# A change to a kernel

A Trainium2 kernel in raw Bass. Each change is traced through the code before it is run; then its result is given, and at the end why.

## The inputs

From the reference program:

~~~python
kernel_name = 'mk_adj_preln_d1_adj_r2_b2a7dd'
_drawn_inputs = setup_inputs
def setup_inputs(seed: int=0):
    np.random.seed(seed)
    _w = jnp.asarray
    def _rec_inputs():
        import jax
        import jax.numpy as jnp
        _gk = jax.random.key(seed)
        x = 7.22e-05 + 1 * jax.random.normal(jax.random.fold_in(_gk, 1), (4096, 512), jnp.float32)
        _a = jax.random.bernoulli(jax.random.fold_in(_gk, 2), 0.00195312, (4096, 4096))
        _a = jnp.logical_or(_a, jnp.swapaxes(_a, -1, -2))
        _a = jnp.logical_or(_a, jnp.eye(4096, dtype=bool))
        _af = _a.astype(jnp.float32)
        adj = _af
        return (x, adj)
    x, adj = _rec_inputs()
    def _L0_gnn_setup():
        import jax, jax.numpy as jnp
        import numpy as np
        N = 4096
        D = 512
        key = jax.random.key(seed)
        ks = jax.random.split(key, 13)
        w_scale = 1.0 / np.sqrt(D)
        inp = {'query': jax.random.normal(ks[0], (N, D), dtype=jnp.float32), 'key': jax.random.normal(ks[1], (N, D), dtype=jnp.float32), 'value': jax.random.normal(ks[2], (N, D), dtype=jnp.float32), 'adj_matrix': jax.random.randint(ks[3], (N, N), 0, 2).astype(jnp.float32), 'Wq': jax.random.normal(ks[4], (D, D), dtype=jnp.float32) * w_scale, 'bq': jax.random.normal(ks[5], (D,), dtype=jnp.float32) * 0.01, 'Wk': jax.random.normal(ks[6], (D, D), dtype=jnp.float32) * w_scale, 'bk': jax.random.normal(ks[7], (D,), dtype=jnp.float32) * 0.01, 'Wv': jax.random.normal(ks[8], (D, D), dtype=jnp.float32) * w_scale, 'bv': jax.random.normal(ks[9], (D,), dtype=jnp.float32) * 0.01, 'Wm': jax.random.normal(ks[10], (D, D), dtype=jnp.float32) * w_scale, 'bm': jax.random.normal(ks[11], (D,), dtype=jnp.float32) * 0.01}
        return inp
    _L0_gnn_all = _L0_gnn_setup()
    _L0_gnn_in = {k: v for k, v in _L0_gnn_all.items() if k in ('key', 'value', 'Wq', 'bq', 'Wk', 'bk', 'Wv', 'bv', 'Wm', 'bm')}
    del _L0_gnn_all
    return {'x': x, 'adj': adj, 'L0_gnn_key': _L0_gnn_in['key'], 'L0_gnn_value': _L0_gnn_in['value'], 'L0_gnn_Wq': _L0_gnn_in['Wq'], 'L0_gnn_bq': _L0_gnn_in['bq'], 'L0_gnn_Wk': _L0_gnn_in['Wk'], 'L0_gnn_bk': _L0_gnn_in['bk'], 'L0_gnn_Wv': _L0_gnn_in['Wv'], 'L0_gnn_bv': _L0_gnn_in['bv'], 'L0_gnn_Wm': _L0_gnn_in['Wm'], 'L0_gnn_bm': _L0_gnn_in['bm']}
def setup_inputs(seed=0):
    import zlib
    import numpy as np
    out = dict(_drawn_inputs(seed))
    spreads = {}
    factors = {'L0_gnn_bq': 64.0, 'L0_gnn_bk': 64.0, 'L0_gnn_bv': 6.089, 'L0_gnn_bm': 5.69}
    for name, (base, spread) in spreads.items():
        noise = np.random.default_rng([zlib.crc32(name.encode()), seed]).standard_normal(out[name].shape)
        drawn = base * np.exp(spread * noise) if base else spread * noise
        out[name] = jnp.asarray(drawn.astype(out[name].dtype))
    for name, factor in factors.items():
        out[name] = (out[name] * factor).astype(out[name].dtype)
    return out
~~~

## The kernel

This version passes the check below. Parts that the changes do not touch are left out, as marked.

~~~python
import concourse.bass as bass
from concourse import mybir
from contextlib import ExitStack
def adjacency_attention(nc, x, adj, key, value, Wq, bq, Wk, bk, Wv, bv, Wm, bm, out):
    fp32 = mybir.dt.float32
    fp16 = mybir.dt.float16
    bf16 = mybir.dt.bfloat16
    i32 = mybir.dt.int32
    ALU = mybir.AluOpType
    ACT = mybir.ActivationFunctionType
    X = mybir.AxisListType.X
    P = 128
# ... lines 13 to 18 left out
    PAIRS = 4
    BLK = 2 * PAIRS
    SB = N // (BLK * P)
    UNITS = SB * G * PAIRS
    SPAN = G * PAIRS
# ... lines 24 to 35 left out
    assert ROOT == 64.0 and ND == 4 and G == 4 and VC == 8 and N == SB * BLK * P
# ... lines 37 to 42 left out
    with ctx:
# ... lines 44 to 50 left out
        qT = sb("qT", [P, PAIRS, OPS, 2, 2, P], fp16)
        qrow = sb("qrow", [P, BLK, D])
        Oacc = sb("Oacc", [P, BLK, D])
# ... lines 54 to 77 left out
        kq = sb("kq", [P, 2])
        ounit = sb("ounit", [P, 1])
        cst = sb("cst", [P, 1])
        mhalf, half = sb("mhalf", [P, 1]), sb("half", [P, 1])
        hscale, eps = sb("hscale", [P, 1]), sb("eps", [P, 1])
        bn = sb("bn", [P, 2, 6])
        mv = sb("mv", [P, 2, 2])
        rstd = sb("rstd", [P, 2, 3])
        cvec = sb("cvec", [P, BLK, 3])
        qst = sb("qst", [P, BLK, 5])
        unit = sb("unit", [P, 2 * BLK])
        per = sb("per", [P, 2 * BLK])
        rs = sb("rs", [P, 2 * BLK, 3])
        mrun, nb = sb("mrun", [P, BLK, G]), sb("nb", [P, BLK, G])
        ps, corr = sb("ps", [P, BLK, G]), sb("corr", [P, BLK, G])
        lsum = sb("lsum", [P, BLK, G])
        rcp = sb("rcp", [P, 2, 2])
        kd = nc.dram_tensor("k_pieces", (G, OPS, P, 4 * CW), fp16, kind="Internal").ap()
        vd = nc.dram_tensor("v_chunks", (G * VC, P, 2 * D), fp16, kind="Internal").ap()
        def bank(name):
            return ctx.enter_context(nc.psum_tensor(name, [P, 512], fp32))
        Sb, Sc, Se = bank("Sb"), bank("Sc"), bank("Se")
        O = [bank("O0"), bank("O1")]
        Mb = [bank("M0"), bank("M1")]
        XB = bank("XB")
        BANK_OF = {1: Sb, 6: Sb, 7: Sb, 2: Sc, 4: Sc, 5: Se, 3: Se}
        A_BANKS = [Sb, Sc, Se, O[0]]
        ones = vin[0:1, 0, 0:P]
        oflat = Oacc[:, :, :].rearrange("p b d -> p (b d)")
        Wq_sb = oflat[:, 0:2048].rearrange("p (k d) -> p k d", k=ND)
        Wk_sb = oflat[:, 2048:4096].rearrange("p (k d) -> p k d", k=ND)
        vflat = Vb[:, :, :, :].rearrange("p v h d -> p (v h d)").bitcast(fp32)
        Wm_sb = vflat[:, 0:2048].rearrange("p (k d) -> p k d", k=ND)
        Wv_sb = vflat[:, 2048:4096].rearrange("p (k d) -> p k d", k=ND)
        WmT = pT[:, :, :, :, :].rearrange("p s h m n -> p (s h m n)").bitcast(fp32).rearrange("p (k d) -> p k d", k=ND)
        reps = ph[:, :, :, :, :].rearrange("p s t h d -> p (s t h d)").bitcast(fp32)
        def rep(i):
            return reps[:, i * ND * P:(i + 1) * ND * P].rearrange("p (k n) -> p k n", k=ND)
        bqrep, bkrep, bvrep = rep(0), rep(1), rep(2)
        kflat = Kb[:, :, :, :, :, :].rearrange("p o s h c n -> p (o s h c n)").bitcast(fp32)
        qflat = qrow[:, :, :].rearrange("p b d -> p (b d)")
        qTflat = qT[:, :, :, :, :, :].rearrange("p r o h c n -> p (r o h c n)").bitcast(fp32)
        zt = [Zb[:, t, :, :].rearrange("p i n -> p (i n)") for t in range(2)]
        K_TILE = [zt[0], zt[1], qflat[:, 0:2048], qflat[:, 2048:4096],
                  kflat[:, 0:2048], kflat[:, 2048:4096], kflat[:, 4096:6144], qTflat[:, 0:2048]]
        V_ORDER = [2, 3, 4, 5, 6, 7, 0, 1]
        v_slots = [oflat[:, 0:2048], oflat[:, 2048:4096], pT[:, :, :, :, :].rearrange("p s h m n -> p (s h m n)").bitcast(fp32)]
        V_TILE = [v_slots[s] for s in (0, 1, 2, 0, 1, 0, 1, 0)]
        V_AFTER = [None, None, None, 0, 1, 3, 4, 5]
        V_BY_ACT, V_BY_DVE = [2, 0, 4, 6, 7], [1, 3, 5]
        K0C = oflat.rearrange("p (t s d) -> p t s d", t=4, s=4)
        KT_BANKS = [O[0], O[1], XB]
        a_scrap = drop[:, :].bitcast(bf16)
        d_scrap = kin[:, :, :].rearrange("p t d -> p (t d)").bitcast(bf16)
        vout = xr[:, :].bitcast(fp16).rearrange("p (h d) -> p h d", h=2)
        JOBS = [("Q", 0), ("Q", 1)]
        EARLY, END = {}, {}
        def add_job(where, it, job):
            where[it] = len(JOBS)
            JOBS.append(job)
        add_job(END, 0, ("Q", 2))
        add_job(END, 1, ("Q", 3))
        for b in range(1, SB):
            for r in range(PAIRS):
                add_job(EARLY, SPAN * (b - 1) + 13 + r, ("Q", b * PAIRS + r))
        JOB_AT = {job: n for n, job in enumerate(JOBS)}
        def job_rows(n):
            kk = (2 * JOBS[n][1]) % BLK
            return qrow[:, kk, :], qrow[:, kk + 1, :]
        KJOBS = [(g, t) for g in range(1, G) for t in range(4)]
        NK = len(KJOBS)
        KJ_AT = {2: [0, 1], 3: [2, 3]}
        for m in range(4, NK):
            KJ_AT[m] = [m]
        ROUNDS = [(0, 2), (2, 4), (4, 6), (6, 7)]
        NR = len(ROUNDS)
        AT_ONE = {1: [(0, 0)], 2: [(0, 1)], 4: [(0, 2)], 5: [(0, 3)]}
        AT_TWO = {0: [(0, 0)], 1: [(0, 1)], 2: [(0, 2)], 3: [(0, 3), (1, 0)], 4: [(1, 1)], 5: [(1, 2)], 6: [(1, 3)]}
        def rounds_at(it, at):
            jobs = KJ_AT.get(it, [])
# ... lines 158 to 167 stand in the diff
            return kin[:, :, :]
        kstage = qh[:, :, :, :].rearrange("p o h d -> p (o h d)").rearrange("p (o h c n) -> p o h c n", o=OPS, h=2, c=2)
        FIRST_IN, FIRST_THROUGH = 6, 4
        IN_AT = {0: [6, 7]}
        THROUGH_AT = {0: [4, 5], 1: [6, 7]}
        for b in range(1, SB):
            for k in range(BLK):
                IN_AT[SPAN * (b - 1) + 4 + k] = [b * BLK + k]
                THROUGH_AT[SPAN * (b - 1) + 5 + k] = [b * BLK + k]
        def out_block(n, i):
            if 0 <= n < UNITS and (n // PAIRS) % G == G - 1:
                return n // SPAN * BLK + 2 * (n % PAIRS) + i
            return None
        LAST = UNITS + 4
        AUX = [("prep", k) for k in range(FIRST_THROUGH)]
        for it in range(LAST):
            if out_block(it - 3, 0) is not None:
                AUX.append(("out", out_block(it - 3, 0)))
            AUX += [("prep", k) for k in THROUGH_AT.get(it, [])]
            if out_block(it - 3, 1) is not None:
                AUX.append(("out", out_block(it - 3, 1)))
        A_PREP = {k: a for a, (w, k) in enumerate(AUX) if w == "prep"}
        A_OUT = {k: a for a, (w, k) in enumerate(AUX) if w == "out"}
        V_CONV = {it: [VC + 2 * (it - 2), VC + 1 + 2 * (it - 2)] for it in range(2, 14)}
        w_in = [sem(f"w_in{k}") for k in range(ND)]
        m_in, wv_in, bm_in, b_in = sem("m_in"), sem("wv_in"), sem("bm_in"), sem("b_in")
        kt_in = [sem(f"kt_in{g}") for g in range(8)]
        vt_in = [sem(f"vt_in{g}") for g in range(8)]
        x_in = [sem(f"x_in{s}") for s in range(2)]
        x2_in = sem("x2_in")
        stored = [sem(f"stored{s}") for s in range(2)]
        adj_in = [sem(f"adj_in{i}") for i in range(2)]
        pT_in = [sem(f"pT_in{k}") for k in range(4)]
        k_in = [sem(f"k_in{o}") for o in range(OPS)]
        kd_out = [sem(f"kd_out{o}") for o in range(OPS)]
        v_in = [sem(f"v_in{s}") for s in range(VS)]
        vd0_out, vd_out = sem("vd0_out"), sem("vd_out")
        vin_in = [sem(f"vin_in{k}") for k in range(2)]
        kin_in = [sem(f"kin_in{k}") for k in range(3)]
        kc, kx_mm, kx_hi, kx_lo, kj_out = sem("kc"), sem("kx_mm"), sem("kx_hi"), sem("kx_lo"), sem("kj_out")
        ho_in = sem("ho_in")
        j_out = [sem(f"j_out{h}") for h in range(2)]
        kt_mm, kt_hi, kt_lo, comb0 = sem("kt_mm"), sem("kt_hi"), sem("kt_lo"), sem("comb0")
        ident_ready, reps_ready = sem("ident_ready"), sem("reps_ready")
        start_mm, start_hi, start_act, start_dve = sem("start_mm"), sem("start_hi"), sem("start_act"), sem("start_dve")
        w_rows = sem("w_rows")
        ksq_a, ksq_d, vsq_a, vsq_d = sem("ksq_a"), sem("ksq_d"), sem("vsq_a"), sem("vsq_d")
        part_max, gm_flat, gm_max, gm_root, gm_all = (sem("part_max"), sem("gm_flat"), sem("gm_max"),
                                                      sem("gm_root"), sem("gm_all"))
        a_small, b_small, k_small, v_small = sem("a_small"), sem("b_small"), sem("k_small"), sem("v_small")
        ounit_ready, gmw = sem("ounit_ready"), sem("gmw")
        v0_hi, v0_lo, v_hi, v_lo = sem("v0_hi"), sem("v0_lo"), sem("v_hi"), sem("v_lo")
        bn_ready, stats_ready, rstd_step, rstd_ready = sem("bn_ready"), sem("stats_ready"), sem("rstd_step"), sem("rstd_ready")
        relu_seen = sem("relu_seen")
        xn_ready, row_hi, h_lo, o_lo, dotted = sem("xn_ready"), sem("row_hi"), sem("h_lo"), sem("o_lo"), sem("dotted")
        proj, m_free = sem("proj"), sem("m_free")
        q_max, q_chain, u_chain, q_scaled = sem("q_max"), sem("q_chain"), sem("u_chain"), sem("q_scaled")
        comb, j_hi, j_lo_p = sem("comb"), sem("j_hi"), sem("j_lo_p")
        prod, pv = sem("prod"), sem("pv")
        snap, cadd, masked, absd, dropd, maxd, nbd = (sem("snap"), sem("cadd"), sem("masked"), sem("absd"),
                                                      sem("dropd"), sem("maxd"), sem("nbd"))
        expd, p_hi, p_lo, lsumd, oacc, rcpd, xr_ready, res = (sem("expd"), sem("p_hi"), sem("p_lo"), sem("lsumd"),
                                                              sem("oacc"), sem("rcpd"), sem("xr_ready"), sem("res"))
        def wait(eng, s, v):
            if v > 0:
                eng.wait_ge(s, v)
        def prod_n(n, p):
            return OPS * n + ORDER.index(p) + 1
        def v_turn(q):
            return sum(1 for k in range(VC, q + 1) if k % VS == q % VS)
        def is_unit(n):
            return 0 <= n < UNITS
        def group(n):
            return (n // PAIRS) % G
        def blk16(n, i):
            return (n // SPAN * BLK + 2 * (n % PAIRS) + i) % (2 * BLK)
        def blk8(n, i):
            return 2 * (n % PAIRS) + i
        block = ctx.enter_context(nc.Block())
        @block.sync
        def _(sp):
# ... lines 249 to 254 left out
            def prep_T(k):
                wait(sp, h_lo, k + 1)
                wait(sp, proj, A_PREP[k] - 1)
                row_T(A_PREP[k])
# ... lines 259 to 270 left out
            def job_send(n, h):
# ... lines 272 to 274 left out
                n0 = (job[1] // PAIRS - 1) * SPAN + 12 + job[1] % PAIRS
# ... lines 276 to 278 left out
                sp.dma_start_transpose(qT[:, job[1] % PAIRS, lo:hi, :, :, :].rearrange("p o h c n -> p (o h c) n"),
                                       qh[:, lo:hi, :, :].rearrange("p o h d -> p (o h d)")).then_inc(j_out[h], 16)
            def k_load(n, p):
                phase = n // PAIRS + 1
                if n % PAIRS != PAIRS - 1 or phase >= SB * G or not is_unit(n):
# ... lines 284 to 298 left out
            def v_load(q):
# ... lines 300 to 302 left out
                if old >= 0:
                    phase, j = old // VC, old % VC
                    wait(sp, pv, 16 * (PAIRS * phase + PAIRS - 1) + VC + j + 1)
# ... lines 306 to 313 left out
            def store(k):
                wait(sp, res, k + 1)
                wait(sp, stored[k % 2], 16 * (k // 2))
                sp.dma_start(out[k * P:(k + 1) * P, :], Oacc[:, k % BLK, :]).then_inc(stored[k % 2], 16)
# ... lines 318 to 353 left out
            for it in range(LAST):
                n, u, v = it, it - 1, it - 2
                p_T(it - 2, 1, 1)
                if it >= 2:
                    for k in IN_AT.get(it - 1, []):
# ... lines 359 to 379 left out
                if v % PAIRS == PAIRS - 1 and v >= 0:
                    v_load(VC * (v // PAIRS + 1))
                    v_load(VC * (v // PAIRS + 1) + 1)
# ... lines 383 to 394 left out
                for k in IN_AT.get(it + 1, []):
# ... lines 396 to 402 left out
                if v % PAIRS == PAIRS - 1 and v >= 0:
                    v_load(VC * (v // PAIRS + 1) + 2)
                    v_load(VC * (v // PAIRS + 1) + 3)
                p_T(u, 1, 0)
                if v % PAIRS == PAIRS - 1 and v >= 0:
                    for j in range(4, VC - 1):
                        v_load(VC * (v // PAIRS + 1) + j)
# ... lines 410 to 412 left out
                if v % PAIRS == PAIRS - 1 and v >= 0:
                    v_load(VC * (v // PAIRS + 1) + VC - 1)
# ... lines 415 to 422 left out
        def _(pool):
# ... lines 424 to 442 left out
            def h_low(k):
                wait(pool, row_hi, A_PREP[k] + 1)
                nc.gpsimd.tensor_tensor(row[:, 1, :], xq[:, k % 2, :], row[:, 0, :], ALU.subtract).then_inc(h_lo, 1)
            def combine(n):
# ... lines 447 to 451 left out
                if n >= PAIRS:
                    pool.wait_ge(kx_mm, NR * NK)
                nc.gpsimd.tensor_tensor(cs[:, 0, :], x1a, x1b, ALU.add).then_inc(comb, 1)
                nc.gpsimd.tensor_tensor(cs[:, 2, :], x0a, x1a, ALU.subtract).then_inc(comb, 1)
                wait(pool, comb, 4 * n + 1)
                nc.gpsimd.tensor_tensor(cs[:, 1, :], cs[:, 0, :], x0a, ALU.subtract).then_inc(comb, 1)
                wait(pool, comb, 4 * n + 3)
                nc.gpsimd.tensor_tensor(cs[:, 3, :], x0b, cs[:, 1, :], ALU.subtract).then_inc(comb, 1)
            def key_combine(m):
                x0, x1 = kin_of(m)[:, 0, :], kin_of(m)[:, 1, :]
                wait(pool, kx_mm, NR * m)
                pool.wait_ge(kin_in[m % 3], 16 * (m // 3 + 1))
                pool.wait_ge(j_lo_p, 3 * PAIRS)
                nc.gpsimd.tensor_tensor(cs[:, 0, :], x1[:, 0:HALF], x0[:, 0:HALF], ALU.subtract).then_inc(kc, 1)
                nc.gpsimd.tensor_tensor(cs[:, 2, :], x1[:, HALF:D], x1[:, 0:HALF], ALU.subtract).then_inc(kc, 1)
                wait(pool, kc, 4 * m + 1)
                nc.gpsimd.tensor_tensor(cs[:, 1, :], x1[:, HALF:D], cs[:, 0, :], ALU.subtract).then_inc(kc, 1)
                wait(pool, kc, 4 * m + 3)
                nc.gpsimd.tensor_tensor(cs[:, 3, :], x0[:, HALF:D], cs[:, 1, :], ALU.subtract).then_inc(kc, 1)
            def q_low(n):
                x0, x1 = job_rows(n)
                dst = qh
                wait(pool, j_hi, 3 * n + 1)
                nc.gpsimd.tensor_tensor(dst[:, 0:2, 1, :], x0.rearrange("p (o d) -> p o d", o=2), dst[:, 0:2, 0, :],
                                        ALU.subtract).then_inc(j_lo_p, 1)
                wait(pool, j_hi, 3 * n + 2)
                nc.gpsimd.tensor_tensor(dst[:, 2, 1, :], x1[:, HALF:D], dst[:, 2, 0, :], ALU.subtract).then_inc(j_lo_p, 1)
                wait(pool, j_hi, 3 * n + 3)
                nc.gpsimd.tensor_tensor(dst[:, 3:7, 1, :], cs[:, :, :], dst[:, 3:7, 0, :], ALU.subtract).then_inc(j_lo_p, 1)
            def mask(n, i):
                wait(pool, cadd, 4 * n + 2 + 2 * i)
                wait(pool, adj_in[i], 16 * (n + 1))
                nc.gpsimd.tensor_tensor(Zb[:, n % 2, i, :], Zb[:, n % 2, i, :], adjb[:, i, :], ALU.mult).then_inc(masked, 1)
            def add_bias(k):
                wait(pool, x2_in, 16 * (k + 1))
                nc.gpsimd.tensor_tensor(xr[:, :], xr[:, :], obias[:, :], ALU.add).then_inc(xr_ready, 1)
            def root_of(c, n):
                pool.wait_ge(gm_max, n)
                nc.gpsimd.tensor_tensor(gmax[0:1, c + 1:c + 2], gmax[0:1, c:c + 1], half[0:1, :], ALU.pow).then_inc(gm_root, 1)
            rstd_of(0)
            rstd_of(1)
            h_low(0)
            h_low(1)
            rstd_of(2)
            rstd_of(3)
            h_low(2)
            h_low(3)
            pool.wait_ge(kt_in[0], 16)
            pool.wait_ge(kt_in[1], 16)
            pool.wait_ge(start_mm, 6)
            k0, k1 = [z.rearrange("p (s d) -> p s d", s=4) for z in zt]
            nc.gpsimd.tensor_tensor(K0C[:, 0, :, :], k1[:, :, 0:HALF], k0[:, :, 0:HALF], ALU.subtract).then_inc(comb0, 1)
            pool.wait_ge(comb0, 1)
            nc.gpsimd.tensor_tensor(K0C[:, 1, :, :], k1[:, :, HALF:D], K0C[:, 0, :, :], ALU.subtract).then_inc(comb0, 1)
            root_of(4, 2)
            nc.gpsimd.tensor_tensor(K0C[:, 2, :, :], k1[:, :, HALF:D], k1[:, :, 0:HALF], ALU.subtract).then_inc(comb0, 1)
            pool.wait_ge(comb0, 2)
            nc.gpsimd.tensor_tensor(K0C[:, 3, :, :], k0[:, :, HALF:D], K0C[:, 1, :, :], ALU.subtract).then_inc(comb0, 1)
            combine(0)
            q_low(0)
            rstd_of(4)
            rstd_of(5)
            h_low(4)
            h_low(5)
            combine(1)
            q_low(1)
            for it in range(LAST):
                n, u = it, it - 1
                if is_unit(u):
                    mask(u, 1)
                if out_block(it - 3, 0) is not None:
                    add_bias(out_block(it - 3, 0))
                if it in EARLY:
                    combine(EARLY[it])
                if it > 0:
                    for k in IN_AT.get(it, []):
                        rstd_of(k)
                if is_unit(n):
                    mask(n, 0)
                if it == 0:
                    for k in IN_AT[0]:
                        rstd_of(k)
                if out_block(it - 3, 1) is not None:
# ... lines 535 to 540 stand in the diff
                    q_low(EARLY[it])
# ... lines 542 to 549 stand in the diff
        def _(pe):
            def split_product(ps_, lhs, rhs, start, stop, onto=False):
                nc.tensor.matmul(ps_, lhs[0], rhs[0], start=start, stop=False, skip_group_check=onto)
                nc.tensor.matmul(ps_, lhs[0], rhs[1], start=False, stop=False, skip_group_check=onto)
                return nc.tensor.matmul(ps_, lhs[1], rhs[0], start=False, stop=stop, skip_group_check=onto)
            def project(a, weights):
                wait(pe, ho_in, 16 * (a + 1))
                if a >= 2:
                    what, k = AUX[a - 2]
                    if what == "prep":
# ... lines 560 to 567 stand in the diff
                last.then_inc(proj, 1)
            def flat_max(c0, cols, n):
                pe.wait_ge(part_max, n)
                for c in range(cols):
                    last = nc.tensor.matmul(XB[0:1, c * P:(c + 1) * P], c0[:, c:c + 1], ident[:, :], start=True, stop=True)
                last.then_inc(gm_flat, 1)
            def spread_max(c, s, n):
                pe.wait_ge(s, n)
                nc.tensor.matmul(XB[:, 300:301], ones, gmax[0:1, c:c + 1], start=True, stop=True).then_inc(gm_all, 1)
            def a_chunk(k):
                pe.wait_ge(w_in[k], 32)
                for s in range(ND):
                    last = nc.tensor.matmul(A_BANKS[s][:, :], Wq_sb[:, k, s * P:(s + 1) * P], Wk_sb[:, k, :],
                                            start=(k == 0), stop=(k == ND - 1))
                    if k == ND - 1:
                        last.then_inc(start_mm, 1)
            a_chunk(0)
            a_chunk(1)
            for k in range(2, ND):
                pe.wait_ge(w_in[k], 32)
            pe.wait_ge(reps_ready, 1)
            for k in range(ND):
                nc.tensor.matmul(O[1][:, :], bkrep[:, k, :], Wq_sb[:, k, :], start=(k == 0), stop=(k == ND - 1))
            for k in range(ND):
                last = nc.tensor.matmul(Mb[1][:, 0:1], bkrep[:, k, :], bqc[:, k:k + 1], start=(k == 0), stop=(k == ND - 1))
            last.then_inc(start_mm, 1)
            a_chunk(2)
            pe.wait_ge(ident_ready, 2)
            flat_max(wmax[:, 0:2], 2, 1)
            spread_max(2, gm_max, 1)
            a_chunk(3)
            pe.wait_ge(a_small, 1)
            for k in range(ND):
                last = nc.tensor.matmul(XB[:, :], bqrep[:, k, :], Wk_sb[:, k, :], start=(k == 0), stop=(k == ND - 1))
            last.then_inc(start_mm, 1)
            pe.wait_ge(start_dve, ND)
            project(0, A_sb)
            pe.wait_ge(w_rows, 1)
            project(1, A_sb)
            project(2, A_sb)
            pe.wait_ge(w_rows, 2)
            flat_max(kst[:, 0:1], 1, 2)
            spread_max(5, gm_root, 1)
            project(3, A_sb)
            def key_transposes(at):
                o = K_OP[ORDER[at]]
                rows = zt[1 if o == 2 else 0].rearrange("p (s d) -> p s d", s=4)
                left = HALF if o in (1, 2) else 0
                if o >= 3:
                    pe.wait_ge(comb0, {3: 1, 4: 2, 5: 3, 6: 4}[o])
                for c in range(2):
                    m = 2 * at + c
                    wait(pe, kt_lo, m - 2)
                    if m == 0:
                        pe.wait_ge(start_dve, ND)
                    if m == 1:
                        pe.wait_ge(w_rows, 1)
                    if m == 2:
                        pe.wait_ge(k_small, 1)
                    for s in range(4):
                        src = rows[:, s, left + c * P:left + (c + 1) * P] if o < 3 else K0C[:, o - 3, s, c * P:(c + 1) * P]
                        last = nc.tensor.transpose(KT_BANKS[m % 3][:, s * P:(s + 1) * P], src, ident[:, :])
                    last.then_inc(kt_mm, 1)
            wmv = Wm_sb.rearrange("f s (e k) -> f s k e", k=ND)
            def weight_transposes():
                pe.wait_ge(m_in, 16)
                pe.wait_ge(kt_lo, 2 * OPS)
                for k in range(ND):
                    if k >= 2:
                        pe.wait_ge(start_act, k - 1)
                    for s in range(ND):
                        last = nc.tensor.transpose(O[k % 2][:, s * P:(s + 1) * P], wmv[:, s, k, :], ident[:, :])
                    last.then_inc(start_mm, 1)
            def b_product(s):
                if s == 0:
                    pe.wait_ge(wv_in, 16)
                if s < 2:
                    pe.wait_ge(start_act, ND)
                else:
                    pe.wait_ge(start_dve, ND + s - 1)
                for k in range(ND):
                    last = nc.tensor.matmul(O[s % 2][:, :], Wv_sb[:, k, s * P:(s + 1) * P], WmT[:, k, :],
                                            start=(k == 0), stop=(k == ND - 1))
                last.then_inc(start_mm, 1)
            def out_bias():
                pe.wait_ge(b_small, 1)
                for k in range(ND):
                    last = nc.tensor.matmul(XB[:, :], bvrep[:, k, :], WmT[:, k, :], start=(k == 0), stop=(k == ND - 1))
                last.then_inc(start_mm, 1)
            def key_round(m, k):
                rows = kin_of(m)
                bank = kx_bank(m, k)
                pe.wait_ge(kin_in[m % 3], 16 * (m // 3 + 1))
                wait(pe, kx_lo, kx_before(m, k) + 1)
# ... lines 662 to 667 stand in the diff
                for o in range(o0, o1):
                    for c in range(2):
                        if o < 3:
                            left = (HALF if o > 0 else 0) + c * P
                            src = rows[:, 1 if o == 2 else 0, left:left + P]
                        else:
                            src = cs[:, o - 3, c * P:(c + 1) * P]
                        at = (2 * (o - o0) + c) * P
                        last = nc.tensor.transpose(bank[:, at:at + P], src, ident[:, :])
                last.then_inc(kx_mm, 1)
            def product(n, p):
                o, phase = K_OP[p], n // PAIRS
                if n % PAIRS == 0:
                    if phase == 0:
                        pe.wait_ge(kt_lo, 2 * (ORDER.index(p) + 1))
                    else:
                        pe.wait_ge(k_in[o], 16 * phase)
                if group(n) == 0:
                    j = JOB_AT[("Q", n // SPAN * PAIRS + n % PAIRS)]
                    pe.wait_ge(j_out[0 if Q_OP[p] < 3 else 1], 16 * (j + 1))
                if p == 1:
                    wait(pe, cadd, 4 * (n - 1) + 3)
                    wait(pe, snap, 4 * (n - 1) + 4)
                elif p == 2:
                    wait(pe, cadd, 4 * n)
                elif p == 5:
                    wait(pe, cadd, 4 * (n - 1) + 2)
                elif p == 6:
                    pe.wait_ge(snap, 4 * n + 1)
                elif p == 3:
                    pe.wait_ge(snap, 4 * n + 2)
                elif p == 7:
                    pe.wait_ge(snap, 4 * n + 3)
                else:
                    pe.wait_ge(cadd, 4 * n + 1)
                fresh = p in (1, 2, 4, 5)
                for c in range(2):
                    last = split_product(BANK_OF[p][:, :].rearrange("p (s n) -> p s n", s=4), [qT[:, n % PAIRS, Q_OP[p], h, c, :] for h in range(2)],
                                         [Kb[:, o, :, h, c, :] for h in range(2)], fresh and c == 0, c == 1, onto=not fresh)
                last.then_inc(prod, 1)
            def values(n, c):
                i, j = c // VC, c % VC
                phase = n // PAIRS
                if j % 4 == 0:
                    pe.wait_ge(pT_in[2 * i + j // 4], 16 * (n + 1))
                if j == 0:
                    wait(pe, oacc, 2 * (n - 1) + i + 1)
                if i == 0 and n % PAIRS == 0:
                    if phase == 0:
                        pe.wait_ge(v0_lo, j // 4 + 1)
                    else:
                        q = phase * VC + j
                        pe.wait_ge(v_in[q % VS], 16 * v_turn(q))
                last = split_product(O[i][:, :], [pT[:, 2 * i + j // 4, h, j % 4, :] for h in range(2)],
                                     [Vb[:, (phase * VC + j) % VS, h, :] for h in range(2)], j == 0, j == VC - 1)
                last.then_inc(pv, 1)
            for it in range(LAST):
                n, v = it, it - 2
                c = 0
                for at, p in enumerate(ORDER):
                    if it == 0:
                        if at == 0:
                            key_transposes(0)
                            key_transposes(1)
                        if at + 2 < OPS:
                            key_transposes(at + 2)
                    if is_unit(n):
                        product(n, p)
                    for _ in range(AFTER[at]):
                        if is_unit(v):
                            values(v, c)
                        c += 1
                    for m, k in rounds_at(it, at):
                        key_round(m, k)
                    if at == 1 and it == 1:
                        b_product(2)
                        b_product(3)
                        out_bias()
                    if at == 2 and out_block(it - 3, 0) is not None:
                        project(A_OUT[out_block(it - 3, 0)], B_sb)
                    if at == 3 and it > 1:
                        for k in THROUGH_AT.get(it, []):
                            project(A_PREP[k], A_sb)
                    if at == 5 and out_block(it - 3, 1) is not None:
                        project(A_OUT[out_block(it - 3, 1)], B_sb)
                if it == 0:
                    project(A_PREP[4], A_sb)
                    project(A_PREP[5], A_sb)
# ... lines 756 to 760 left out
                if it == 1:
                    project(A_PREP[6], A_sb)
                    project(A_PREP[7], A_sb)
# ... lines 764 to 767 left out
        def _(act):
# ... lines 769 to 779 left out
            def relu(k):
                wait(act, xn_ready, k + 1)
                wait(act, ho_in, 16 * A_PREP[k])
# ... lines 783 to 785 left out
            def q_scale(k):
                wait(act, q_chain, 4 * k + 4)
                nc.scalar.activation(qrow[:, k % BLK, :], qrow[:, k % BLK, :], ACT.Copy, scale=qst[:, k % BLK, 4:5])\
# ... lines 789 to 802 left out
            def job_high(n):
# ... lines 804 to 807 left out
                if n >= PAIRS:
                    act.wait_ge(kj_out, 16 * NK)
# ... lines 810 to 820 left out
            def round_high(m, k):
                act.wait_ge(kx_mm, NR * m + k + 1)
                for h in range(2):
                    act.wait_ge(j_out[h], 16 * PAIRS)
# ... lines 825 to 839 left out
            nc.scalar.activation(cst[:, :], Mb[1][:, 0:1], ACT.Copy, scale=1.0 / ROOT).then_inc(w_rows, 1)
# ... lines 841 to 847 left out
            nc.scalar.activation(qbias[:, :], XB[:, :], ACT.Copy, scale=ast[:, 6:7]).then_inc(w_rows, 1)
# ... lines 849 to 860 left out
            def adj_load(n, i):
                if is_unit(n):
                    wait(act, masked, 2 * (n - 1) + i + 1)
                    b = n // SPAN * BLK + 2 * (n % PAIRS) + i
# ... lines 865 to 867 left out
            def kin_load(m):
                if m >= NK:
                    return
                g, t = KJOBS[m]
                if m > 2:
                    act.wait_ge(kx_mm, NR * (m - 1 if m > 3 else 0) + 2)
# ... lines 874 to 885 left out
            def k_send(m):
                act.wait_ge(kx_lo, NR * m + NR)
# ... lines 888 to 922 left out
            def o_high(k):
                act.wait_ge(rcpd, 2 * k + 2)
                wait(act, ho_in, 16 * A_OUT[k])
                nc.scalar.activation(row[:, 0, :], Oacc[:, k % BLK, :], ACT.Copy, scale=rcp[:, k % 2, 1:2]).then_inc(row_hi, 1)
# ... lines 927 to 931 left out
            def rounds_high(it, *ats):
                for at in ats:
                    for m, k in rounds_at(it, at):
                        round_high(m, k)
                        if k == NR - 1 and m in (0, 2):
                            k_send(m)
            for it in range(LAST):
# ... lines 939 to 982 left out
                if it > 3 and it in KJ_AT:
                    kin_load(KJ_AT[it][-1] + 1)
# ... lines 985 to 1003 left out
                for k in THROUGH_AT.get(it, []):
                    q_scale(k)
                for k in IN_AT.get(it, []):
# ... lines 1007 to 1018 left out
                if it in KJ_AT:
                    k_send(KJ_AT[it][-1])
# ... lines 1021 to 1038 left out
        def _(dve):
# ... lines 1040 to 1050 left out
            def dot(k):
                dve.wait_ge(h_lo, k + 1)
                dve.wait_ge(w_rows, 1)
                wait(dve, u_chain, 2 * (k - BLK) + 2)
                nc.vector.tensor_tensor_reduce(out=xq[:, k % 2, :], in0=xq[:, k % 2, :], in1=wrow[:, :], scale=1.0,
                                               scalar=cst[:, 0:1], op0=ALU.mult, op1=ALU.add,
                                               accum_out=cvec[:, k % BLK, 2:3]).then_inc(dotted, 1)
            def evict_q(k):
                a, kk = A_PREP[k], k % BLK
                dve.wait_ge(proj, a + 1)
                if k < BLK:
                    dve.wait_ge(w_rows, 2)
                    dve.wait_ge(ksq_a, 4)
                else:
                    dve.wait_ge(j_lo_p, 3 * ((k - BLK) // 2 + 1))
                nc.vector.tensor_tensor(qrow[:, kk, :], Mb[a % 2][:, :], qbias[:, :], ALU.add).then_inc(m_free, 1)
                dve.wait_ge(m_free, k + 1)
# ... lines 1068 to 1077 left out
            def units(k):
                kk, u16 = k % BLK, k % (2 * BLK)
# ... lines 1080 to 1101 left out
            def widest(c, n, cols):
                dve.wait_ge(gm_flat, n)
                return nc.vector.tensor_reduce(gmax[0:1, c:c + cols], XB[0:1, 0:cols * P].rearrange("p (c n) -> p c n", c=cols), X, ALU.max)
# ... lines 1105 to 1122 left out
            scale_of(ast, a_small, XB[:, 300:301], 2.0 ** -40, 2 * TOP / D, D / (2 * TOP) / HS)
# ... lines 1124 to 1148 left out
            def round_low(m, k):
                dve.wait_ge(kx_hi, NR * m + k + 1)
                o0, o1 = ROUNDS[k]
                nc.vector.scalar_tensor_tensor(out=kstage[:, o0:o1, 1, :, :].rearrange("p o c n -> p o (c n)"),
# ... lines 1153 to 1155 left out
                                               op0=ALU.mult, op1=ALU.subtract).then_inc(kx_lo, 1)
# ... lines 1157 to 1184 left out
            scale_of(kst, k_small, XB[:, 300:301], 2.0 ** -40, TOPQ, 1.0 / (TOPQ * TOPQ * ROOT))
# ... lines 1186 to 1200 left out
            def scale_b():
# ... lines 1202 to 1206 left out
                scale_of(bst, b_small, XB[:, 300:301], 2.0 ** -40, 2 * TOP / D, D / (2 * TOP))
            def bias_out():
                dve.wait_ge(start_mm, 15)
                dve.wait_ge(bm_in, 16)
                nc.vector.tensor_tensor(obias[:, :], XB[:, :], obias[:, :], ALU.add).then_inc(start_dve, 1)
            def value_scale():
# ... lines 1213 to 1217 left out
                scale_of(vst, v_small, XB[:, 300:301], 2.0 ** -40, 2 * TOP, 1.0 / (2 * TOP))
# ... lines 1219 to 1268 left out
            def collect(n, i):
# ... lines 1270 to 1273 left out
                if g == 0:
                    b = n // SPAN
                    if b > 0:
                        dve.wait_ge(stored[kk % 2], 16 * (((b - 1) * BLK + kk) // 2 + 1))
                    if n in (2, 3):
                        dve.wait_ge(kx_mm, NR * n)
# ... lines 1280 to 1290 left out
            def o_low(k):
                dve.wait_ge(row_hi, A_OUT[k] + 1)
                nc.vector.scalar_tensor_tensor(out=row[:, 1, :], in0=Oacc[:, k % BLK, :], scalar=rcp[:, k % 2, 1:2], in1=row[:, 0, :],
                                               op0=ALU.mult, op1=ALU.subtract).then_inc(o_lo, 1)
            def residual(k):
# ... lines 1296 to 1300 left out
                nc.vector.scalar_tensor_tensor(out=Oacc[:, k % BLK, :], in0=Mb[a % 2][:, :], scalar=ounit[:, :], in1=xr[:, :],
                                               op0=ALU.mult, op1=ALU.add).then_inc(res, 1)
            for it in range(LAST):
# ... lines 1304 to 1307 left out
                if it > 1:
                    for k in IN_AT.get(it - 1, []):
# ... lines 1310 to 1332 left out
                if it > 0:
                    for k in IN_AT.get(it, []):
# ... lines 1335 to 1345 left out
                if it > 1:
                    for k in IN_AT.get(it, []):
                        normalise(k)
                    for k in THROUGH_AT.get(it, []):
# ... lines 1350 to 1421 left out
~~~

## The check

Each version is built for the chip and then run in the instruction-level simulator with its race detector on. The run must end, and the outputs must be finite and agree with the reference within bounds. A version can fail by a data race, a semaphore race, a deadlock, NaN or inf, wrong values, a read of memory that it has not written, or a refusal by the build. The simulator fills memory that was never written with NaN and refuses most reads of bytes that still belong to an earlier tile.

## Change 1, to the kernel above

~~~diff
--- before.py
+++ after.py
@@ -158,10 +158,15 @@
             where = AT_TWO if len(jobs) == 2 else AT_ONE if jobs else {}
             return [(jobs[a], k) for a, k in where.get(at, [])]
         def kx_bank(m, k):
-            return [XB, Mb[0], Mb[1]][(NR * m + k) % 3] if m < 4 else XB
+            if m < 4:
+                return [XB, Mb[0], Mb[1]][(NR * m + k) % 3]
+            return XB if k % 2 == 0 else Mb[kx_side(m)]
+        def kx_side(m):
+            through = THROUGH_AT.get(m, [])
+            return 1 - A_PREP[through[0]] % 2 if through else 0
         def kx_before(m, k):
             r = NR * m + k
-            return r - 3 if m < 4 else (15 if (m, k) == (4, 0) else r - 1)
+            return r - 3 if m < 4 else (15 if m == 4 and k < 2 else r - 2)
         def kin_of(m):
             if m in (1, 2):
                 return Oacc[:, 2 + 2 * m:4 + 2 * m, :]
@@ -535,6 +540,8 @@
                     add_bias(out_block(it - 3, 1))
                 for m in KJ_AT.get(it, [])[1:]:
                     key_combine(m)
+                for m in KJ_AT.get(it + 1, [])[:1]:
+                    key_combine(m)
                 for k in IN_AT.get(it, []):
                     h_low(k)
                 if it in EARLY:
@@ -542,8 +549,6 @@
                 if it in END:
                     combine(END[it])
                     q_low(END[it])
-                for m in KJ_AT.get(it + 1, [])[:1]:
-                    key_combine(m)
                 if it == 1:
                     root_of(6, 4)
         @block.tensor
@@ -560,8 +565,8 @@
                         pe.wait_ge(m_free, k + 1)
                     else:
                         pe.wait_ge(res, k + 1)
-                if a in (BLK, BLK + 1):
-                    pe.wait_ge(kx_lo, NR * PAIRS)
+                if a >= BLK and what == "prep":
+                    pe.wait_ge(kx_lo, NR * min(NK, k - BLK + 5))
                 for f in range(ND):
                     last = split_product(Mb[a % 2][:, :], [ho[:, a % 2, h, f, :] for h in range(2)],
                                          [weights[:, h, f, :] for h in range(2)], f == 0, f == ND - 1)
@@ -662,6 +667,8 @@
                 if m == 0 and k == 0:
                     pe.wait_ge(m_free, BLK)
                     pe.wait_ge(v_small, 1)
+                if m > 4 and k == 1:
+                    pe.wait_ge(m_free, BLK + m - 5)
                 if k > 0:
                     pe.wait_ge(kc, 4 * m + min(2 * k, 4))
                 o0, o1 = ROUNDS[k]
~~~

### Trace

1. The hunks, in order.
 - `kx_bank`, `kx_side`, `kx_before`: for m >= 4 the key rounds alternate between `XB` and `Mb[kx_side(m)]`, and the reuse distance becomes 2.
 - Pool loop: `key_combine(m)` for the first job of `KJ_AT.get(it + 1)` moves from after the `END` block to before `h_low`, touching `cs`, `kc`, `kx_mm`, `kin_in` and `j_lo_p`.
 - The second Pool hunk removes the old call site.
 - `project`: the wait on `kx_lo` changes from `a in (8, 9)` to every `a >= BLK` with `what == "prep"`.
 - `key_round`: a new wait on `m_free` at `k == 1`, `m > 4`.

2. Constants. The assert gives 4096 = SB * 8 * 128, so SB = 4, with UNITS = 64, SPAN = 16, NK = 12, NR = 4. `KJ_AT` is {2:[0,1], 3:[2,3], 4:[4], ..., 11:[11]}. `THROUGH_AT` is {0:[4,5], 1:[6,7], 5:[8], ..., 12:[15]} for the first span. `A_PREP[k] = k` for k up to 15, since the first `out` entry comes at it = 15.

3. Do the banks clash with the projections? For m = 4 nothing goes through, so the side is 0. For m = 5, a = 8 uses `Mb[0]` and the side is 1. For m = 6, a = 9 uses `Mb[1]` and the side is 0. For m = 11, a = 14 uses `Mb[0]` and the side is 1. The projection of the same iteration therefore has the other bank.

4. Is reuse among rounds ordered? `key_round` waits for `kx_lo >= kx_before + 1`. Rounds (4,0) and (4,1) wait for 16, covering all of jobs 0 to 3. Round (4,2) has r = 18 and waits for 17, covering the prior `XB` round 16. Round (4,3) waits for 18, covering round 17. Round (5,0) waits for 19, covering round 18. `round_low` itself waits for `kx_hi`, so `kx_lo` also covers ACT's read. This closes.

5. Does a round overwrite a projection not yet evicted? Round (5,1) uses `Mb[1]`, last projected by a = 7, and waits for `m_free >= 8`. Round (6,1) waits for 9, which is block 8 in `Mb[0]`. Round (11,1) waits for 14, block 13 in `Mb[1]`. `evict_q` waits for `m_free >= k + 1` after its own increment, so the count is one per block. Round 3 follows on the same side with no projection there between. Closed.

6. Does a projection overwrite a round? In `project`, `what, k = AUX[a - 2]`, so k is the block two places back. At a = 8, k = 6 and the wait is for 4 * 3 = 12, although rounds 17 and 19 used `Mb[0]`. Is that short? At it = 5 the call stands at `at == 3`, after round (5,1), which waited for `kx_lo >= 20`. Likewise round (6,1) waited for 24 before a = 9. At it = 12 there is no round. There a = 15, k = 13 and the wait is for 40, while `Mb[1]` last held round 47. `product(12, ...)` at `at == 0` waits for `k_in[o] >= 48`, a load of group 3, whose last piece goes out by `k_send(11)` after `kx_lo >= 48`. The body of `k_load` that would join the two is left out, so this link is not shown in full.

7. The moved Pool call. `key_combine(m)` waits for `kx_mm >= 4m`, `kin_in` and
 `pool.wait_ge(j_lo_p, 3 * PAIRS)`, that is 12, on every call. Who raises `j_lo_p`? `q_low(n)` has three `.then_inc(j_lo_p, 1)`, all on Pool, three per job. Pool is one in-order instruction stream: an engine has its own sequencer and program counter, as the Trainium skill's architecture page says, so a blocked wait holds back all later Pool issue.

8. Pool by hand. The prologue calls `q_low(0)` and `q_low(1)`, bringing `j_lo_p` to 6. `JOBS` starts with two entries, then `add_job(END, 0, ("Q", 2))` gives `END[0] = 2` and `add_job(END, 1, ("Q", 3))` gives `END[1] = 3`. At it = 0, `KJ_AT.get(1)` is empty, so no key combine runs; the `END` block calls `combine(2)` and `q_low(2)`, and the count is 9.

9. At it = 1, `KJ_AT.get(1, [])[1:]` is empty. `KJ_AT.get(2, [])[:1]` is [0], so the new position calls `key_combine(0)`. Its `kx_mm` wait is for 0 and is skipped. Its wait for `j_lo_p >= 12` sees at most 9. The missing three come from `q_low(END[1])`, which now stands behind this wait in the same stream. In the old text the call came after `q_low(3)`, and the count was 12. Could another engine supply the three? `q_low` is the only printed raiser, and `evict_q`'s wait for `3 * ((k - BLK) // 2 + 1)` agrees with three per job and no other source. Timing cannot help.

10. Do the later moved calls matter? At it = 2 the call is `key_combine(2)`, waiting for 8 rounds on PE, which take place at it = 2. From it = 4 on, the call waits for round (it,3) before `h_low(it + 4)`, while PE at `it` needs only `h_low(it + 3)`. No further cycle is visible there, although Pool never reaches them.

11. Weighing. The bank alternation is guarded by steps 4 to 6, apart from one link through omitted lines. The moved combine places a wait for 12 before the only instructions that take the count from 9 to 12. That is certain on every schedule and comes at it = 1, before any of the new bank uses. PE's later waits for job 3's transposed rows and for `kc` then cannot be met. The forecast is a deadlock on Pool.

Verdict before the run: it deadlocks (chance of passing: 3 in 100).

### Result

The version deadlocked.

~~~text
DeadlockException: Deadlock detected!
simulate(): machine quiescent with 12 timeline(s) still parked — deadlock:
  Core 0: PL waits for an instruction of its own.
  Core 0: PL is stuck at I-2027 (TensorTensor, kernel.py:470): j_lo_p (Sem222) is 9 and must be >= 12. PL I-2042 (TensorTensor, kernel.py:480) would add 1, but comes 9 instructions after this wait, on the same engine; 38 more instructions would add to it.
  Core 0: DVE is stuck at I-15116 (TensorScalarPtr, kernel.py:1170): start_hi (Sem181) is 6 and must be >= 7. ACT I-11626 (Activation, kernel.py:840) would add 1, but comes 7 instructions after I-11614, where ACT is stuck; 1 more instruction would add to it.
  Core 0: ACT is stuck at I-11614 (Activation, kernel.py:821): comb (Sem220) is 12 and must be >= 16. PL I-2035 (TensorTensor, kernel.py:459) would add 1, but comes 5 instructions after I-2027, where PL is stuc
~~~

## Trying a fix

Step 9 of the trace found this. PL is stuck in `key_combine(0)` at it = 1, with `j_lo_p` 9 against 12, and `q_low(3)` follows it. DVE and ACT wait behind it. The repair must restore the old order there only; the cut tail is not needed.

~~~diff
--- before.py
+++ after.py
@@ -541,5 +541,5 @@
                 for m in KJ_AT.get(it, [])[1:]:
                     key_combine(m)
-                for m in KJ_AT.get(it + 1, [])[:1]:
+                for m in KJ_AT.get(it + 1, [])[:1] if it > 1 else []:
                     key_combine(m)
                 for k in IN_AT.get(it, []):
@@ -551,4 +551,5 @@
                     q_low(END[it])
                 if it == 1:
+                    key_combine(0)
                     root_of(6, 4)
         @block.tensor
~~~

`q_low(3)` now brings `j_lo_p` to 12 before `key_combine(0)` waits, and `root_of(6, 4)` still follows. From it = 2 the moved calls and new banks stay. At it = 4, `key_combine(5)` needs `kx_mm` 20, whose rounds show no need of `h_low(8)`. Two risks remain: left-out orders on ACT and DVE could close a cycle, and the wait of `project(15)` for 40 leans on the likely `k_in` chain. Neither outweighs the restored order. Chance of passing: 85 in 100.

The patched version passed the check.

The run confirms that the restored order at `it == 1` ends the deadlock and that the rest agrees with the reference in the simulator; the patched version was not run on a chip. The patch cures the fault. It gives up the early call only at `it == 1`, where no `h_low` runs. The left-out `k_load` link stays a guess. In `project`, the wait on `kx_lo` still takes `k` from `AUX[a - 2]`. A mend, not tried here, would count that wait alone from the projection's own block, which gives 48 at a = 15; the wait on `m_free` must keep the block two places back.

## Why change 1 failed

The deciding rule is that an engine's stream does not pass its own unmet wait, so increments that the same engine issues later cannot meet it. The message shows this, and the Trainium skill's architecture page agrees: each engine has its own instruction stream and synchronises through semaphores. Before the change, the call site after the `END` block protected the wait. A chip would hang too (not run).

The trace in hindsight. The forecast was right. Step 9 decided it, with step 8's count; both hold. Step 6 rested on the left-out body of `k_load` for the link from `kx_lo >= 48` to `product(12, ...)`. The patch does not touch those lines, and the patched version passed, so the simulator raised no objection to that order; this does not settle the chip. Step 10's view that the later moved calls form no cycle fits that pass, since the patched version keeps the early position for `it > 1`.

To carry over. When a call is moved earlier within one engine's stream, list every wait inside it and count, for each iteration that runs it, whether the increments that the wait needs from that same engine still come before it.
